# A change to a kernel

A Trainium2 kernel in Tile for eight cores. Each change is traced through the code before it is run; then its result is given, and at the end why.

## The inputs

From the reference program:

~~~python
kernel_name = 'mk_flamingo_gated_d1_seqx_r4_378b94'
~~~

The reference program's inputs, by name, type and shape, before any split over the cores:

~~~text
x: bfloat16 [16, 256, 256]
ctx_1024: bfloat16 [16, 256, 256]
g_xattn: bfloat16 [1]
g_ffn: bfloat16 [1]
L0_xattn_gamma_media: bfloat16 [256]
L0_xattn_beta_media: bfloat16 [256]
L0_xattn_gamma_lat: bfloat16 [256]
L0_xattn_beta_lat: bfloat16 [256]
L0_xattn_Wq: bfloat16 [256, 1024]
L0_xattn_bq: bfloat16 [1024]
L0_xattn_Wkv: bfloat16 [256, 2048]
L0_xattn_bkv: bfloat16 [2048]
L0_xattn_Wo: bfloat16 [1024, 256]
L0_xattn_bo: bfloat16 [256]
L0_ffn_Wg: bfloat16 [256, 8]
L0_ffn_bg: bfloat16 [8]
L0_ffn_W1: bfloat16 [8, 256, 1024]
L0_ffn_b1: bfloat16 [8, 1024]
L0_ffn_W2: bfloat16 [8, 1024, 256]
L0_ffn_b2: bfloat16 [8, 256]
~~~

## The kernel

This version passes the check below.

~~~python
import numpy as np
from concourse import bass, mybir
AF = mybir.ActivationFunctionType
OP = mybir.AluOpType
AX = mybir.AxisListType
BF = mybir.dt.bfloat16
F32 = mybir.dt.float32
EPS = 1e-5
H, DH, D, INNER, E, F = 8, 128, 256, 1024, 8, 1024
def input_shard_spec():
    s = (("core_a", "core_b", "hbm"), None, None)
    return {"x": s, "ctx_1024": s}
def kernel(tc, ins, outs):
    nc = tc.nc
    ins = {k: v[(slice(None),) * len(v.shape)] for k, v in ins.items()}
    x, ctx = ins["x"], ins["ctx_1024"]
    Wq, Wkv, Wo = ins["L0_xattn_Wq"], ins["L0_xattn_Wkv"], ins["L0_xattn_Wo"]
    W1, W2 = ins["L0_ffn_W1"], ins["L0_ffn_W2"]
    out = outs[0][:, :, :]
    ident_np = np.eye(128, dtype=np.float32)
    ident_d = nc.inline_tensor(ident_np, name="ident_c")
    iota_d = nc.inline_tensor(np.tile(np.arange(8, dtype=np.float32), (128, 1)), name="iota8_c")
    with (
        tc.sbuf_pool(name="const", bufs=1) as cp,
        tc.sbuf_pool(name="work", bufs=2) as wp,
    ):
        def load_tokens(src, name):
            t = cp.tile([128, 4, D], BF, name=name)
            v = src.flatten_outer_dims().rearrange("(n p) d -> p n d", p=128)
            nc.sync.dma_start(out=t[:], in_=v)
            return t
        xt = load_tokens(x, "xt")
        ct = load_tokens(ctx, "ct")
        ident = cp.tile([128, 128], F32, name="ident")
        nc.scalar.dma_start(out=ident[:], in_=ident_d[:])
        rows = cp.tile([128, 128], BF, name="rows")
        nc.vector.memset(rows[:], 0.0)
        R = {}
        r0 = 0
        for nm, n in (("L0_xattn_gamma_media", 2), ("L0_xattn_beta_media", 2), ("L0_xattn_gamma_lat", 2),
                      ("L0_xattn_beta_lat", 2), ("L0_xattn_bq", 8), ("L0_xattn_bkv", 16), ("L0_ffn_b1", 64)):
            src = ins[nm]
            src = src.flatten() if len(src.shape) > 1 else src
            nc.scalar.dma_start(out=rows[r0:r0 + n, :], in_=src.rearrange("(n p) -> n p", p=128))
            R[nm] = r0
            r0 += n
        wq = cp.tile([128, 2, INNER], BF, name="wq")
        nc.sync.dma_start(out=wq[:], in_=Wq.rearrange("(k p) n -> p k n", p=128))
        wkv = cp.tile([128, 2, 2 * INNER], BF, name="wkv")
        nc.sync.dma_start(out=wkv[:], in_=Wkv.rearrange("(k p) n -> p k n", p=128))
        wo = cp.tile([128, 8, D], BF, name="wo")
        nc.sync.dma_start(out=wo[:], in_=Wo.rearrange("(k p) n -> p k n", p=128))
        bo = cp.tile([1, D], BF, name="bo")
        nc.scalar.dma_start(out=bo[:], in_=ins["L0_xattn_bo"].rearrange("(o n) -> o n", o=1))
        ga = cp.tile([128, 2], BF, name="ga")
        nc.scalar.dma_start(out=ga[:, 0:1], in_=ins["g_xattn"].rearrange("(o n) -> o n", o=1).broadcast_to([128, 1]))
        nc.scalar.dma_start(out=ga[:, 1:2], in_=ins["g_ffn"].rearrange("(o n) -> o n", o=1).broadcast_to([128, 1]))
        bg = cp.tile([128, E], BF, name="bg")
        nc.scalar.dma_start(out=bg[:], in_=ins["L0_ffn_bg"].rearrange("(o n) -> o n", o=1).broadcast_to([128, E]))
        wg = cp.tile([128, 2, E], BF, name="wg")
        nc.scalar.dma_start(out=wg[:], in_=ins["L0_ffn_Wg"].rearrange("(k p) n -> p k n", p=128))
        b2 = cp.tile([E, D], BF, name="b2")
        nc.scalar.dma_start(out=b2[:], in_=ins["L0_ffn_b2"])
        iota8 = cp.tile([128, E], F32, name="iota8")
        nc.scalar.dma_start(out=iota8[:], in_=iota_d[:])
        w1, w2 = [], []
        for e in range(E):
            a = cp.tile([128, 2, F], BF, name=f"w1_{e}")
            nc.sync.dma_start(out=a[:], in_=W1[e].rearrange("(k p) n -> p k n", p=128))
            w1.append(a)
            b = cp.tile([128, 8, D], BF, name=f"w2_{e}")
            nc.sync.dma_start(out=b[:], in_=W2[e].rearrange("(k p) n -> p k n", p=128))
            w2.append(b)
        identb = cp.tile([128, 128], BF, name="identb")
        nc.vector.tensor_copy(identb[:], ident[:])
        ones = cp.tile([1, 128], BF, name="ones")
        nc.vector.memset(ones[:], 1.0)
        tg = cp.tile([128, 2], F32, name="tg")
        nc.scalar.activation(tg[:], ga[:], AF.Tanh)
        wgf = cp.tile([128, 2, E], F32, name="wgf")
        nc.gpsimd.tensor_copy(wgf[:], wg[:])
        bgf = cp.tile([128, E], F32, name="bgf")
        nc.gpsimd.tensor_copy(bgf[:], bg[:])
        cols = cp.tile([128, 128], F32, name="cols")
        x2 = cp.tile([128, 4, D], F32, name="x2")
        scale = DH ** -0.5
        def stats(src, mul, add, tag):
            st = wp.tile([128, 6], F32, name="st", bufs=4)
            nc.vector.bn_stats(st[:], src)
            mv = wp.tile([128, 2], F32, name="mv", bufs=4)
            nc.vector.bn_aggr(mv[:], st[:])
            r = wp.tile([128, 1], F32, name="rs", bufs=4)
            nc.vector.tensor_scalar(r[:], mv[:, 1:2], mul, add, OP.mult, OP.add)
            nc.scalar.activation(r[:], r[:], AF.Ln)
            nc.scalar.activation(r[:], r[:], AF.Exp, scale=-0.5)
            return mv, r
        with tc.sbuf_pool(name="att", bufs=1) as ap_, tc.sbuf_pool(name="awork", bufs=2) as awp:
            kvT = ap_.tile([128, 2, 1024], BF, name="kvT")
            qT = ap_.tile([128, H, 512], BF, name="qT")
            kT = ap_.tile([128, H, 1024], BF, name="kT")
            vv = ap_.tile([128, 8, INNER], BF, name="vv")
            oT = ap_.tile([128, H, 512], BF, name="oT")
            with tc.psum_pool(name="ps_a", bufs=2) as pp:
                pc = pp.tile([128, 128], BF, name="pt", tag="pt")
                nc.tensor.transpose(pc[:], rows[:], identb[:])
                nc.vector.tensor_copy(cols[:], pc[:])
                cs = cp.tile([128, 8], F32, name="cs")
                nc.vector.tensor_scalar(cs[:], cols[:, R["L0_xattn_bq"]:R["L0_xattn_bq"] + 8], scale, None, OP.mult)
                def col(nm, i):
                    return cols[:, R[nm] + i:R[nm] + i + 1]
                for b in range(2):
                    for which, src in (("lat", xt), ("media", ct)):
                        xh = wp.tile([128, 2, D], BF, name="xh", bufs=4)
                        for i in range(2):
                            n = 2 * b + i
                            if which == "lat":
                                mv, r = stats(src[:, n, :], 1.0 + EPS, EPS * EPS, "l")
                            else:
                                mv, r = stats(src[:, n, :], 1.0, EPS, "m")
                            nc.vector.tensor_scalar(xh[:, i, :], src[:, n, :], mv[:, 0:1], r[:], OP.subtract, OP.mult)
                        for k in range(2):
                            pt = pp.tile([128, 256], BF, name="pt", tag="pt")
                            for i in range(2):
                                nc.tensor.transpose(pt[:, i * 128:(i + 1) * 128], xh[:, i, k * 128:(k + 1) * 128], identb[:])
                            o = b * 512 + (256 if which == "lat" else 0)
                            nc.vector.tensor_scalar(kvT[:, k, o:o + 256], pt[:], col(f"L0_xattn_gamma_{which}", k),
                                                    col(f"L0_xattn_beta_{which}", k), OP.mult, OP.add)
            with (
                tc.psum_pool(name="ps_mm", bufs=2) as pmm,
                tc.psum_pool(name="ps_sim", bufs=3) as psim,
                tc.psum_pool(name="ps_pt", bufs=2) as ppt,
                tc.psum_pool(name="ps_o", bufs=1) as po,
            ):
                lat2 = kvT[:].rearrange("p k (b t) -> p k b t", b=2)
                flip = [0]
                def evac(dst, src, bias):
                    flip[0] ^= 1
                    if bias is None:
                        if flip[0]:
                            nc.scalar.copy(dst, src)
                        else:
                            nc.vector.tensor_copy(dst, src)
                    else:
                        if flip[0]:
                            nc.scalar.activation(dst, src, AF.Identity, bias=bias)
                        else:
                            nc.vector.tensor_scalar(dst, src, bias, None, OP.add)
                def proj_v(jt):
                    for c in range(2):
                        p = pmm.tile([128, 512], F32, name="mm", tag="mm")
                        for k in range(2):
                            nc.tensor.matmul(p[:], kvT[:, k, jt * 128:(jt + 1) * 128],
                                             wkv[:, k, INNER + c * 512:INNER + (c + 1) * 512], start=k == 0, stop=k == 1)
                        evac(vv[:, jt, c * 512:(c + 1) * 512], p[:], None)
                def proj_qk(h):
                    p = pmm.tile([128, 512], F32, name="mm", tag="mm")
                    for k in range(2):
                        nc.tensor.matmul(p[:], wq[:, k, h * 128:(h + 1) * 128], lat2[:, k, :, 256:512],
                                         start=k == 0, stop=k == 1)
                    nc.vector.tensor_scalar(qT[:, h, :], p[:], scale, cs[:, h:h + 1], OP.mult, OP.add)
                    for b in range(2):
                        p = pmm.tile([128, 512], F32, name="mm", tag="mm")
                        for k in range(2):
                            nc.tensor.matmul(p[:], wkv[:, k, h * 128:(h + 1) * 128], kvT[:, k, b * 512:(b + 1) * 512],
                                             start=k == 0, stop=k == 1)
                        evac(kT[:, h, b * 512:(b + 1) * 512], p[:], col("L0_xattn_bkv", h))
                def attend(b, h):
                    pt = ppt.tile([128, 4, 256], BF, name="ptT", tag="ptT")
                    for it in range(2):
                        s = psim.tile([128, 512], F32, name="sim", tag="sim")
                        q0 = b * 256 + it * 128
                        nc.tensor.matmul(s[:], qT[:, h, q0:q0 + 128], kT[:, h, b * 512:(b + 1) * 512], start=True, stop=True)
                        nm = wp.tile([128, 1], F32, name="nm", bufs=4)
                        nc.vector.tensor_reduce(nm[:], s[:], AX.X, OP.max, negate=True)
                        P = awp.tile([128, 512], BF, name="P", bufs=4)
                        sm = wp.tile([128, 1], F32, name="sm", bufs=4)
                        nc.scalar.activation(P[:], s[:], AF.Exp, bias=nm[:], accum_out=sm[:])
                        Pn = awp.tile([128, 512], BF, name="Pn", bufs=4)
                        rc = wp.tile([128, 1], F32, name="rc", bufs=4)
                        nc.vector.reciprocal(rc[:], sm[:])
                        nc.gpsimd.tensor_scalar(Pn[:], P[:], rc[:], None, OP.mult)
                        for j in range(4):
                            nc.tensor.transpose(pt[:, j, it * 128:(it + 1) * 128], Pn[:, j * 128:(j + 1) * 128], identb[:])
                    PT = awp.tile([128, 4, 256], BF, name="PT", bufs=3)
                    nc.vector.tensor_copy(PT[:], pt[:])
                    o = po.tile([128, 256], F32, name="o", tag="o")
                    for j in range(4):
                        nc.tensor.matmul(o[:], vv[:, b * 4 + j, h * 128:(h + 1) * 128], PT[:, j, :], start=j == 0, stop=j == 3)
                    nc.vector.tensor_scalar(oT[:, h, b * 256:(b + 1) * 256], o[:], col("L0_xattn_bkv", 8 + h), None, OP.add)
                def project_out(n):
                    p = pmm.tile([128, 512], F32, name="mm", tag="mm")
                    nc.tensor.matmul(p[:, 0:256], ones[:], bo[:], start=True, stop=False)
                    for h in range(H):
                        nc.tensor.matmul(p[:, 0:256], oT[:, h, n * 128:(n + 1) * 128], wo[:, h, :], start=False, stop=h == 7)
                    nc.vector.scalar_tensor_tensor(x2[:, n, :], p[:, 0:256], tg[:, 0:1], xt[:, n, :], OP.mult, OP.add)
                for jt in range(4):
                    proj_v(jt)
                for h in range(H):
                    proj_qk(h)
                    attend(0, h)
                    if h % 2 == 1:
                        proj_v(4 + h // 2)
                project_out(0)
                project_out(1)
                for h in range(H):
                    attend(1, h)
                project_out(2)
                project_out(3)
        with tc.sbuf_pool(name="ffn", bufs=1) as fp:
            xn = fp.tile([128, 4, D], F32, name="xn")
            xnT = fp.tile([128, 2, 512], F32, name="xnT")
            xnTb = fp.tile([128, 2, 512], BF, name="xnTb")
            wts = fp.tile([128, 4, E], F32, name="wts")
            acc = fp.tile([128, 4, D], F32, name="acc")
            with tc.psum_pool(name="ps_g", bufs=2) as pg:
                for n in range(4):
                    mv, r = stats(x2[:, n, :], 1.0, EPS, "f")
                    nc.vector.tensor_scalar(xn[:, n, :], x2[:, n, :], mv[:, 0:1], r[:], OP.subtract, OP.mult)
                    for k in range(2):
                        t = pg.tile([128, 128], F32, name="tt", tag="tt")
                        nc.tensor.transpose(t[:], xn[:, n, k * 128:(k + 1) * 128], ident[:])
                        nc.vector.tensor_copy(xnT[:, k, n * 128:(n + 1) * 128], t[:])
                        nc.scalar.copy(xnTb[:, k, n * 128:(n + 1) * 128], t[:])
                    g = pg.tile([128, E], F32, name="g", tag="g")
                    for k in range(2):
                        nc.tensor.matmul(g[:], xnT[:, k, n * 128:(n + 1) * 128], wgf[:, k, :], start=k == 0, stop=k == 1)
                    gs = wp.tile([128, E], F32, name="gs")
                    nc.vector.tensor_tensor(gs[:], g[:], bgf[:], OP.add)
                    nc.vector.tensor_scalar(gs[:], gs[:], 1.0 / (1.0 + 1e-6), None, OP.mult)
                    mx = wp.tile([128, 8], F32, name="mx")
                    ix = wp.tile([128, 8], mybir.dt.uint32, name="ix")
                    nc.vector.max(mx[:], gs[:])
                    nc.vector.max_index(ix[:], mx[:], gs[:])
                    ixf = wp.tile([128, 2], F32, name="ixf")
                    nc.vector.tensor_copy(ixf[:], ix[:, 0:2])
                    ev = wp.tile([128, 1], F32, name="ev")
                    nc.vector.tensor_tensor(ev[:], mx[:, 1:2], mx[:, 0:1], OP.subtract)
                    nc.scalar.activation(ev[:], ev[:], AF.Exp)
                    a = wp.tile([128, 2], F32, name="aw")
                    nc.vector.tensor_scalar(a[:, 1:2], ev[:], 1.0, None, OP.add)
                    nc.vector.reciprocal(a[:, 0:1], a[:, 1:2])
                    nc.vector.tensor_tensor(a[:, 1:2], a[:, 0:1], ev[:], OP.mult)
                    o1 = wp.tile([128, E], F32, name="o1")
                    nc.vector.tensor_scalar(o1[:], iota8[:], ixf[:, 0:1], a[:, 0:1], OP.is_equal, OP.mult)
                    o2 = wp.tile([128, E], F32, name="o2")
                    nc.vector.tensor_scalar(o2[:], iota8[:], ixf[:, 1:2], a[:, 1:2], OP.is_equal, OP.mult)
                    nc.vector.tensor_tensor(wts[:, n, :], o1[:], o2[:], OP.add)
                    wb = wp.tile([128, E], BF, name="wb")
                    nc.vector.tensor_copy(wb[:], wts[:, n, :])
                    wT = pg.tile([E, 128], BF, name="wT", tag="wT")
                    nc.tensor.transpose(wT[:], wb[:], identb[:])
                    wTs = wp.tile([E, 128], BF, name="wTs")
                    nc.vector.tensor_copy(wTs[:], wT[:])
                    pb = pg.tile([128, D], F32, name="pb", tag="pb")
                    nc.tensor.matmul(pb[:], wTs[:], b2[:], start=True, stop=True)
                    nc.vector.tensor_copy(acc[:, n, :], pb[:])
            with (
                tc.psum_pool(name="ps_h", bufs=4) as ph,
                tc.psum_pool(name="ps_y", bufs=4) as py,
            ):
                for e in range(E):
                    hT = wp.tile([128, 8, 512], BF, name="hT", bufs=2)
                    for m in range(8):
                        p = ph.tile([128, 512], F32, name="hp", tag="hp")
                        for k in range(2):
                            nc.tensor.matmul(p[:], w1[e][:, k, m * 128:(m + 1) * 128], xnTb[:, k, :], start=k == 0, stop=k == 1)
                        nc.scalar.activation(hT[:, m, :], p[:], AF.Silu, bias=col("L0_ffn_b1", e * 8 + m))
                    for n in range(4):
                        y = py.tile([128, D], F32, name="y", tag="y")
                        for m in range(8):
                            nc.tensor.matmul(y[:], hT[:, m, n * 128:(n + 1) * 128], w2[e][:, m, :], start=m == 0, stop=m == 7)
                        nc.vector.scalar_tensor_tensor(acc[:, n, :], y[:], wts[:, n, e:e + 1], acc[:, n, :], OP.mult, OP.add)
            mine = fp.tile([128, 4, D], BF, name="mine")
            every = fp.tile([128, 8, 4, D], BF, name="every")
            for n in range(4):
                nc.vector.scalar_tensor_tensor(mine[:, n, :], acc[:, n, :], tg[:, 1:2], x2[:, n, :], OP.mult, OP.add)
            with tc.collective(replica_groups=[list(range(8))], shared_outs=[every[:]], sems=1) as cc:
                (recv,) = cc.sems
                cc.remote_dma_broadcast_einops(every[:], mine[:], remote_sem=recv, repeat="R p n f -> S p R n f")
                cc.wait_inc(recv, 16, acquire=[every[:]])
            ov = out.flatten_outer_dims().rearrange("(r n p) d -> p (r n) d", p=128, n=4)
            nc.sync.dma_start(out=ov, in_=every[:].rearrange("p r n d -> p (r n) d"))
~~~

## The check

Each version is built for the chip and then run in the instruction-level simulator with its race detector on. The run must end, and the outputs must be finite and agree with the reference within bounds. A version can fail by a data race, a semaphore race, a deadlock, NaN or inf, wrong values, a read of memory that it has not written, or a refusal by the build. The simulator fills memory that was never written with NaN and refuses most reads of bytes that still belong to an earlier tile. Tile gives a tile its slot at its first write; tiles of one tag take their slots in the order in which the code first writes them, while other ready work may be reordered; a deadlock over slots is found when the kernel is built.

## Change 1, to the kernel above

~~~diff
--- before.py
+++ after.py
@@ -19,6 +19,13 @@
     out = outs[0][:, :, :]
     ident_np = np.eye(128, dtype=np.float32)
     ident_d = nc.inline_tensor(ident_np, name="ident_c")
+    F16 = mybir.dt.float16
+    iota1_d = nc.inline_tensor(np.tile(np.arange(1, 513, dtype=np.float16), (128, 1)), name="iota1_c")
+    tri_d = nc.inline_tensor(np.triu(np.ones((128, 128), np.float32), 1), name="tri_c")
+    tt = np.arange(128)
+    wrapA_d = nc.inline_tensor((tt[:, None] % 16 == tt[None, :] % 16).astype(np.float32), name="wrapA_c")
+    wrapB_d = nc.inline_tensor((tt[:, None] // 16 == np.arange(8)[None, :]).astype(np.float32), name="wrapB_c")
+    e512_d = nc.inline_tensor(np.tile(1024.0 * np.arange(8, dtype=np.float32), (128, 1)), name="e512_c")
     iota_d = nc.inline_tensor(np.tile(np.arange(8, dtype=np.float32), (128, 1)), name="iota8_c")
     with (
         tc.sbuf_pool(name="const", bufs=1) as cp,
@@ -63,6 +70,16 @@
         nc.scalar.dma_start(out=b2[:], in_=ins["L0_ffn_b2"])
         iota8 = cp.tile([128, E], F32, name="iota8")
         nc.scalar.dma_start(out=iota8[:], in_=iota_d[:])
+        iota1 = cp.tile([128, 512], F16, name="iota1")
+        nc.scalar.dma_start(out=iota1[:], in_=iota1_d[:])
+        tri = cp.tile([128, 128], F32, name="tri")
+        nc.scalar.dma_start(out=tri[:], in_=tri_d[:])
+        wrapA = cp.tile([128, 128], F32, name="wrapA")
+        nc.scalar.dma_start(out=wrapA[:], in_=wrapA_d[:])
+        wrapB = cp.tile([128, 8], F32, name="wrapB")
+        nc.scalar.dma_start(out=wrapB[:], in_=wrapB_d[:])
+        e512 = cp.tile([128, 8], F32, name="e512")
+        nc.scalar.dma_start(out=e512[:], in_=e512_d[:])
         w1, w2 = [], []
         for e in range(E):
             a = cp.tile([128, 2, F], BF, name=f"w1_{e}")
@@ -76,7 +93,11 @@
         ones = cp.tile([1, 128], BF, name="ones")
         nc.vector.memset(ones[:], 1.0)
         tg = cp.tile([128, 2], F32, name="tg")
-        nc.scalar.activation(tg[:], ga[:], AF.Tanh)
+        nc.scalar.preload_act_table_set("natural_log_exp_and_others")
+        nc.scalar.activation(tg[:], ga[:], AF.Exp, scale=2.0)
+        nc.vector.tensor_scalar(tg[:], tg[:], 1.0, None, OP.add)
+        nc.vector.reciprocal(tg[:], tg[:])
+        nc.vector.tensor_scalar(tg[:], tg[:], -2.0, 1.0, OP.mult, OP.add)
         wgf = cp.tile([128, 2, E], F32, name="wgf")
         nc.gpsimd.tensor_copy(wgf[:], wg[:])
         bgf = cp.tile([128, E], F32, name="bgf")
@@ -178,7 +199,7 @@
                         Pn = awp.tile([128, 512], BF, name="Pn", bufs=4)
                         rc = wp.tile([128, 1], F32, name="rc", bufs=4)
                         nc.vector.reciprocal(rc[:], sm[:])
-                        nc.gpsimd.tensor_scalar(Pn[:], P[:], rc[:], None, OP.mult)
+                        nc.vector.tensor_scalar(Pn[:], P[:], rc[:], None, OP.mult)
                         for j in range(4):
                             nc.tensor.transpose(pt[:, j, it * 128:(it + 1) * 128], Pn[:, j * 128:(j + 1) * 128], identb[:])
                     PT = awp.tile([128, 4, 256], BF, name="PT", bufs=3)
@@ -208,72 +229,157 @@
                 project_out(3)
         with tc.sbuf_pool(name="ffn", bufs=1) as fp:
             xn = fp.tile([128, 4, D], F32, name="xn")
+            xnb = fp.tile([128, 4, D], BF, name="xnb")
             xnT = fp.tile([128, 2, 512], F32, name="xnT")
-            xnTb = fp.tile([128, 2, 512], BF, name="xnTb")
-            wts = fp.tile([128, 4, E], F32, name="wts")
-            acc = fp.tile([128, 4, D], F32, name="acc")
-            with tc.psum_pool(name="ps_g", bufs=2) as pg:
+            xb = fp.tile([128, 4, D], F32, name="xb")
+            w12 = fp.tile([128, 4, 2], F32, name="w12")
+            pos1 = fp.tile([128, 4, E], F32, name="pos1")
+            cnt = fp.tile([128, E], mybir.dt.int32, name="cnt")
+            idx = fp.tile([128, 64], mybir.dt.uint16, name="idx")
+            trib = fp.tile([128, 128], BF, name="trib")
+            nc.gpsimd.tensor_copy(trib[:], tri[:])
+            onesb = fp.tile([128, 128], BF, name="onesb")
+            nc.gpsimd.memset(onesb[:], 1.0)
+            OH = fp.tile([128, 4, 2, E], F32, name="OH")
+            M = fp.tile([128, 4, E], BF, name="M")
+            with tc.psum_pool(name="ps_g", bufs=1) as pg:
+                g = pg.tile([128, 4, E], F32, name="g")
                 for n in range(4):
                     mv, r = stats(x2[:, n, :], 1.0, EPS, "f")
                     nc.vector.tensor_scalar(xn[:, n, :], x2[:, n, :], mv[:, 0:1], r[:], OP.subtract, OP.mult)
+                    nc.gpsimd.tensor_copy(xnb[:, n, :], xn[:, n, :])
+                    t = pg.tile([128, 2, 128], F32, name="tt", tag="tt", bufs=2)
                     for k in range(2):
-                        t = pg.tile([128, 128], F32, name="tt", tag="tt")
-                        nc.tensor.transpose(t[:], xn[:, n, k * 128:(k + 1) * 128], ident[:])
-                        nc.vector.tensor_copy(xnT[:, k, n * 128:(n + 1) * 128], t[:])
-                        nc.scalar.copy(xnTb[:, k, n * 128:(n + 1) * 128], t[:])
-                    g = pg.tile([128, E], F32, name="g", tag="g")
+                        nc.tensor.transpose(t[:, k, :], xn[:, n, k * 128:(k + 1) * 128], ident[:])
+                    nc.scalar.copy(xnT[:, :, n * 128:(n + 1) * 128], t[:])
                     for k in range(2):
-                        nc.tensor.matmul(g[:], xnT[:, k, n * 128:(n + 1) * 128], wgf[:, k, :], start=k == 0, stop=k == 1)
-                    gs = wp.tile([128, E], F32, name="gs")
-                    nc.vector.tensor_tensor(gs[:], g[:], bgf[:], OP.add)
-                    nc.vector.tensor_scalar(gs[:], gs[:], 1.0 / (1.0 + 1e-6), None, OP.mult)
-                    mx = wp.tile([128, 8], F32, name="mx")
-                    ix = wp.tile([128, 8], mybir.dt.uint32, name="ix")
-                    nc.vector.max(mx[:], gs[:])
-                    nc.vector.max_index(ix[:], mx[:], gs[:])
-                    ixf = wp.tile([128, 2], F32, name="ixf")
-                    nc.vector.tensor_copy(ixf[:], ix[:, 0:2])
-                    ev = wp.tile([128, 1], F32, name="ev")
-                    nc.vector.tensor_tensor(ev[:], mx[:, 1:2], mx[:, 0:1], OP.subtract)
-                    nc.scalar.activation(ev[:], ev[:], AF.Exp)
-                    a = wp.tile([128, 2], F32, name="aw")
-                    nc.vector.tensor_scalar(a[:, 1:2], ev[:], 1.0, None, OP.add)
-                    nc.vector.reciprocal(a[:, 0:1], a[:, 1:2])
-                    nc.vector.tensor_tensor(a[:, 1:2], a[:, 0:1], ev[:], OP.mult)
-                    o1 = wp.tile([128, E], F32, name="o1")
-                    nc.vector.tensor_scalar(o1[:], iota8[:], ixf[:, 0:1], a[:, 0:1], OP.is_equal, OP.mult)
-                    o2 = wp.tile([128, E], F32, name="o2")
-                    nc.vector.tensor_scalar(o2[:], iota8[:], ixf[:, 1:2], a[:, 1:2], OP.is_equal, OP.mult)
-                    nc.vector.tensor_tensor(wts[:, n, :], o1[:], o2[:], OP.add)
-                    wb = wp.tile([128, E], BF, name="wb")
-                    nc.vector.tensor_copy(wb[:], wts[:, n, :])
+                        nc.tensor.matmul(g[:, n, :], xnT[:, k, n * 128:(n + 1) * 128], wgf[:, k, :], start=k == 0, stop=k == 1)
+                gs = fp.tile([128, 4, E], F32, name="gs")
+                nc.vector.tensor_tensor(gs[:], g[:], bgf[:, None, :].broadcast_to([128, 4, E]), OP.add)
+                nc.vector.tensor_scalar(gs[:], gs[:], 1.0 / (1.0 + 1e-6), None, OP.mult)
+                mx = fp.tile([128, 4, 8], F32, name="mx")
+                ix = fp.tile([128, 4, 8], mybir.dt.uint32, name="ix")
+                for n in range(4):
+                    nc.vector.max(mx[:, n, :], gs[:, n, :])
+                for n in range(4):
+                    nc.vector.max_index(ix[:, n, :], mx[:, n, :], gs[:, n, :])
+                ixf = fp.tile([128, 4, 2], F32, name="ixf")
+                nc.vector.tensor_copy(ixf[:], ix[:, :, 0:2])
+                nc.vector.tensor_tensor(OH[:], iota8[:, None, None, :].broadcast_to([128, 4, 2, E]),
+                                        ixf[:, :, :, None].broadcast_to([128, 4, 2, E]), OP.is_equal)
+                nc.vector.tensor_tensor(M[:], OH[:, :, 0, :], OH[:, :, 1, :], OP.add)
+                C = pg.tile([128, 4, E], F32, name="C")
+                N = pg.tile([128, E], F32, name="N")
+                for n in range(4):
+                    nc.tensor.matmul(N[:], onesb[:], M[:, n, :], start=n == 0, stop=n == 3)
+                for n in range(4):
+                    for n2 in range(n):
+                        nc.tensor.matmul(C[:, n, :], onesb[:], M[:, n2, :], start=n2 == 0, stop=False)
+                    nc.tensor.matmul(C[:, n, :], trib[:], M[:, n, :], start=n == 0, stop=True)
+                nc.vector.tensor_scalar(cnt[:], N[:], 1.0, None, OP.max)
+                nc.vector.scalar_tensor_tensor(pos1[:], C[:], 1.0, M[:], OP.add, OP.mult)
+                ev = fp.tile([128, 4, 1], F32, name="ev")
+                nc.vector.tensor_tensor(ev[:], mx[:, :, 1:2], mx[:, :, 0:1], OP.subtract)
+                nc.scalar.activation(ev[:], ev[:], AF.Exp)
+                dn = fp.tile([128, 4, 1], F32, name="dn")
+                nc.vector.tensor_scalar(dn[:], ev[:], 1.0, None, OP.add)
+                nc.vector.reciprocal(w12[:, :, 0:1], dn[:])
+                nc.vector.tensor_tensor(w12[:, :, 1:2], w12[:, :, 0:1], ev[:], OP.mult)
+                nc.vector.tensor_scalar(w12[:], w12[:], tg[:, 1:2], None, OP.mult)
+                sl = fp.tile([128, 4, E], F32, name="sl")
+                nc.vector.scalar_tensor_tensor(sl[:], C[:], 2.0, e512[:, None, :].broadcast_to([128, 4, E]), OP.mult, OP.add)
+                so = fp.tile([128, 4, 2, E], F32, name="so")
+                nc.vector.tensor_tensor(so[:], OH[:], sl[:, :, None, :].broadcast_to([128, 4, 2, E]), OP.mult)
+                s12 = fp.tile([128, 4, 2], F32, name="s12")
+                nc.vector.tensor_reduce(s12[:], so[:], AX.X, OP.add)
+                rb = fp.tile([128, 4, 2, 8], F32, name="rb")
+                nc.vector.tensor_tensor(rb[:], wrapB[:, None, None, :].broadcast_to([128, 4, 2, 8]),
+                                        s12[:, :, :, None].broadcast_to([128, 4, 2, 8]), OP.mult)
+                pi = pg.tile([128, 64], F32, name="pi")
+                nc.tensor.matmul(pi[:], wrapA[:], rb[:].rearrange("p a b c -> p (a b c)"), start=True, stop=True)
+                nc.vector.tensor_copy(idx[:], pi[:])
+                wo2 = fp.tile([128, 4, 2, E], F32, name="wo2")
+                nc.vector.tensor_tensor(wo2[:], OH[:], w12[:, :, :, None].broadcast_to([128, 4, 2, E]), OP.mult)
+                wb = fp.tile([128, 4, E], BF, name="wb")
+                nc.vector.tensor_tensor(wb[:], wo2[:, :, 0, :], wo2[:, :, 1, :], OP.add)
+                for n in range(4):
                     wT = pg.tile([E, 128], BF, name="wT", tag="wT")
-                    nc.tensor.transpose(wT[:], wb[:], identb[:])
+                    nc.tensor.transpose(wT[:], wb[:, n, :], identb[:])
                     wTs = wp.tile([E, 128], BF, name="wTs")
                     nc.vector.tensor_copy(wTs[:], wT[:])
                     pb = pg.tile([128, D], F32, name="pb", tag="pb")
                     nc.tensor.matmul(pb[:], wTs[:], b2[:], start=True, stop=True)
-                    nc.vector.tensor_copy(acc[:, n, :], pb[:])
+                    nc.vector.tensor_tensor(xb[:, n, :], pb[:], x2[:, n, :], OP.add)
+            EN = mybir.EngineType
+            _, vals = nc.values_load_multi_w_load_instructions(cnt[0:1, 0:E], engines=[EN.PE, EN.Activation, EN.DVE], min_val=1, max_val=512, skip_runtime_bounds_check_because="counts of 512 tokens, clamped to at least 1")
+            ms = []
+            pe_s = [nc.tensor.shape_register(i) for i in range(E)]
+            ac_s = [nc.scalar.shape_register(i) for i in range(E)]
+            dp_s = [nc.vector.shape_register(i) for i in range(E)]
+            dx_s = [nc.vector.shape_register(E + i) for i in range(E)]
+            dy_s = [nc.vector.shape_register(2 * E + i) for i in range(E)]
+            moves = {"pe": [], "act": [], "dve": []}
+            for i in range(0, E, 4):
+                moves["pe"].append(nc.tensor.move_shape(pe_s[i:i + 4], [[(1, vals[j])] for j in range(i, i + 4)]))
+                moves["act"].append(nc.scalar.move_shape(ac_s[i:i + 4], [[(1, vals[j])] for j in range(i, i + 4)]))
+                moves["dve"].append(nc.vector.move_shape(dp_s[i:i + 4], [[(1, vals[j])] for j in range(i, i + 4)]))
+                moves["dve"].append(nc.vector.move_shape(dx_s[i:i + 4], [[(1, vals[j]), (512, 2)] for j in range(i, i + 4)]))
+                moves["dve"].append(nc.vector.move_shape(dy_s[i:i + 4], [[(2, vals[j]), (1, 2)] for j in range(i, i + 4)]))
+            def after(bi, eng):
+                for m in moves[eng]:
+                    tc.add_manual_dep(bi.ins, m.ins.name, mybir.DependencyInfo(mybir.DependencyClass.NoSync, mybir.DependencyReason.DATA), reason="shape")
+            yall = fp.tile([128, E, 512, 2], BF, name="yall")
+            nc.gpsimd.memset(yall[:].rearrange("p e s k -> p (e s k)").bitcast(mybir.dt.uint32), 0)
+            mine = fp.tile([128, 4, D], BF, name="mine")
+            every = fp.tile([128, 8, 4, D], BF, name="every")
             with (
-                tc.psum_pool(name="ps_h", bufs=4) as ph,
-                tc.psum_pool(name="ps_y", bufs=4) as py,
+                tc.psum_pool(name="ps_x", bufs=1) as px,
+                tc.psum_pool(name="ps_h", bufs=3) as ph,
+                tc.psum_pool(name="ps_y", bufs=1) as py,
             ):
                 for e in range(E):
+                    xg = px.tile([128, 2, 512], F32, name="xg", tag="xg")
+                    Ps = []
+                    for n in range(4):
+                        Pm = wp.tile([128, 512], BF, name="Pm", bufs=8)
+                        after(nc.vector.tensor_scalar(Pm[:].shape_from_register(dp_s[e]), iota1[:].shape_from_register(dp_s[e]),
+                                                pos1[:, n, e:e + 1], None, OP.is_equal), "dve")
+                        Ps.append(Pm)
+                    for k in range(2):
+                        for n in range(4):
+                            after(nc.tensor.matmul(xg[:, k, :].shape_from_register(pe_s[e]), xnb[:, n, k * 128:(k + 1) * 128],
+                                             Ps[n][:].shape_from_register(pe_s[e]), start=n == 0, stop=n == 3), "pe")
+                    xs = wp.tile([128, 2, 512], BF, name="xs", bufs=2)
+                    after(nc.vector.tensor_copy(xs[:].shape_from_register(dx_s[e]), xg[:].shape_from_register(dx_s[e])), "dve")
                     hT = wp.tile([128, 8, 512], BF, name="hT", bufs=2)
                     for m in range(8):
                         p = ph.tile([128, 512], F32, name="hp", tag="hp")
                         for k in range(2):
-                            nc.tensor.matmul(p[:], w1[e][:, k, m * 128:(m + 1) * 128], xnTb[:, k, :], start=k == 0, stop=k == 1)
-                        nc.scalar.activation(hT[:, m, :], p[:], AF.Silu, bias=col("L0_ffn_b1", e * 8 + m))
-                    for n in range(4):
-                        y = py.tile([128, D], F32, name="y", tag="y")
+                            after(nc.tensor.matmul(p[:].shape_from_register(pe_s[e]), w1[e][:, k, m * 128:(m + 1) * 128],
+                                             xs[:, k, :].shape_from_register(pe_s[e]), start=k == 0, stop=k == 1), "pe")
+                        after(nc.scalar.activation(hT[:, m, :].shape_from_register(ac_s[e]), p[:].shape_from_register(ac_s[e]),
+                                             AF.Silu, bias=col("L0_ffn_b1", e * 8 + m)), "act")
+                    y = py.tile([128, 2, 512], F32, name="y", tag="y")
+                    for dm in range(2):
                         for m in range(8):
-                            nc.tensor.matmul(y[:], hT[:, m, n * 128:(n + 1) * 128], w2[e][:, m, :], start=m == 0, stop=m == 7)
-                        nc.vector.scalar_tensor_tensor(acc[:, n, :], y[:], wts[:, n, e:e + 1], acc[:, n, :], OP.mult, OP.add)
-            mine = fp.tile([128, 4, D], BF, name="mine")
-            every = fp.tile([128, 8, 4, D], BF, name="every")
-            for n in range(4):
-                nc.vector.scalar_tensor_tensor(mine[:, n, :], acc[:, n, :], tg[:, 1:2], x2[:, n, :], OP.mult, OP.add)
+                            after(nc.tensor.matmul(y[:, dm, :].shape_from_register(pe_s[e]), w2[e][:, m, dm * 128:(dm + 1) * 128],
+                                             hT[:, m, :].shape_from_register(pe_s[e]), start=m == 0, stop=m == 7), "pe")
+                    after(nc.vector.tensor_copy(yall[:, e].rearrange("p s k -> p (s k)").shape_from_register(dy_s[e]),
+                                          y[:].shape_from_register(dx_s[e])), "dve")
+            yg = fp.tile([128, 4, 2, 128, 2], BF, name="yg")
+            with tc.psum_pool(name="ps_c", bufs=2) as pcb:
+                for hf in range(2):
+                    nc.gpsimd.indirect_copy(yg[:, 2 * hf:2 * hf + 2].rearrange("p n c t k -> p (n c t) k"),
+                                            yall[:].rearrange("p e s k -> p (e s) k"), idx[:, hf * 32:(hf + 1) * 32],
+                                            i_know_this_is_slow=True)
+                for n in range(4):
+                    pt = pcb.tile([128, 2, D], BF, name="ct", tag="ct")
+                    for c in range(2):
+                        for k in range(2):
+                            nc.tensor.transpose(pt[:, c, k * 128:(k + 1) * 128], yg[:, n, c, :, k], identb[:])
+                    t1 = wp.tile([128, D], F32, name="t1")
+                    nc.vector.scalar_tensor_tensor(t1[:], pt[:, 0, :], w12[:, n, 0:1], xb[:, n, :], OP.mult, OP.add)
+                    nc.vector.scalar_tensor_tensor(mine[:, n, :], pt[:, 1, :], w12[:, n, 1:2], t1[:], OP.mult, OP.add)
             with tc.collective(replica_groups=[list(range(8))], shared_outs=[every[:]], sems=1) as cc:
                 (recv,) = cc.sems
                 cc.remote_dma_broadcast_einops(every[:], mine[:], remote_sem=recv, repeat="R p n f -> S p R n f")
~~~

### Trace

1. Inventory, in diff order.
- Inline constants: `iota1` (1..512, fp16), `tri`, `wrapA`, `wrapB`, `e512` (1024·e), each with a `cp` tile and a load on the scalar queue.
- `tg`: Tanh becomes Exp, add, reciprocal, affine, behind `preload_act_table_set`.
- `Pn` moves from gpsimd to vector.
- Router: batched over n, in `ps_g` with bufs=1; new `OH`, `M`, `C`, `N`, `pos1`, `cnt`, `idx`, `w12`, `xb`.
- Counts go to registers and to shape registers on PE, ACT and DVE; `after` adds ordering edges.
- Experts: gather by matmul into `xg`, hidden into `hp`, output `y`, packed into `yall`.
- Combine: `indirect_copy` into `yg`, transposes into `ct`, two fused operations into `mine`. The collective is unchanged.

2. Gate. The chain gives exp(2g), +1, 1/(·), then −2·(·)+1, which is 1−2/(e^{2g}+1) = tanh g. The first operation writes `tg` from `ga` and the other three rewrite it in place, as tracked tile accesses. Column 0 is still read by `project_out`, and column 1 is now read by `nc.vector.tensor_scalar(w12[:], w12[:], tg[:, 1:2], ...)`. The function is preserved.

3. `Pn` on vector: bf16 in, fp32 per-partition scalar, SBUF on both sides. The operands are legal, and `rc` is written by the preceding `reciprocal`, a dependency that Tile synchronizes.

4. PSUM of `ps_g`: g 1, tt 2, C 1, N 1, pi 1, wT 1, pb 1, which is 8 banks of 8. The attention pools closed before it. The expert stage: `xg` is 2·512·4 = 4096 B, 2 banks; hp 3; `y` 2; total 7. `ct` is 2·256·2 = 1024 B, one bank, with two buffers, after those pools close. Everything fits.

5. Do several accumulation groups in one bank clear each other? `g[:, n, :]` is k=0 (start) then k=1 (stop) before n+1 begins. For C: n=0 is one `trib` matmul with start; n=1 is `onesb` on M0 (start), then `trib` on M1; n=3 is three `onesb`, the first with start, then `trib`. Groups run one after the other on disjoint columns. The Trainium skill (PSUM) says that `first_mm` clears bits over the bank but not data, so finished columns keep their sums. TensorE matmuls also start and complete in program order. The suspicion ends there.

6. Positions. `np.triu(..., 1)` has tri[t', t]=1 for t'<t, so C is the number of earlier chosen tokens, including previous blocks through `onesb`. `pos1=(C+1)*M` is 0 for unchosen tokens and 1..512 for chosen ones. `iota1` starts at 1, so 0 never matches; integers to 512 are exact in fp16, and 0 or 1 in `M` is exact in bf16. `scalar_tensor_tensor(pos1, C, 1.0, M)` has one tensor input in PSUM, as VectorE requires; `sl` likewise pairs `C` with SBUF `e512`.

7. Empty expert: `cnt` is max(N,1). With N=0 one column of `Pm` is made, all zeros; it flows through as finite data and no token refers to it. Count 512 gives a full bank per k, legal for a matmul.

8. Unwritten bytes. With count c, `Pm` has columns 0..c−1 written, the `xg` matmuls read exactly those, and `xs` copies `[(1, c), (512, 2)]`, that is c columns from each k half. `hp`, `hT` and `y` use c columns too. `yall` gets `[(2, c), (1, 2)]`: element 2s+k, paired with source 512k+s. For c=3: source 0,1,2,512,513,514; destination 0,2,4,1,3,5. That agrees if the first pair is innermost; the reverse order would still pair the same elements. The remainder of `yall` is filled by the gpsimd memset of 8·512·2·2 = 16384 B as 4096 uint32 words, ordered before the DVE writes as an overlapping tile access.

9. Could an instruction use a shape register before `move_shape` sets it? `after(...)` ties each dynamic instruction to every move on its own engine; each engine's registers are set once and never rewritten (PE 8, ACT 8, DVE 24). The loads read `cnt`, written by VectorE. How the builder tracks that load and how many shape registers exist lie outside the printed lines; the Trainium skill does not say.

10. Expert algebra. `xg` = xnbᵀ·P: [token, d] against [token, slot] gives [d, slot]. `w1` contracts d in two halves, and `w2[e][:, m, dm*128:...]` contracts f in eight. `y` is [d in dm, slot]. Silu keeps its per-partition bias. The two k groups of `xg` and the two dm groups of `y` sit in different banks. `Pm` has 8 slots at 4 per expert, `xg` and `y` one each: the next expert's first write waits for a VectorE copy that depends only on the current expert. No cycle appears.

11. Indices. `s12` = 2·C + 1024·e at the chosen expert, at most 7168+1022 = 8190, within uint16 and exact in fp32. `pi[t', (n,c,j)]` sums only t = 16j + t'%16, so column j at partition residue r carries token 16j+r, replicated in each 16-partition group. One half uses 32 columns × 16 = 512 indices, equal to 2·2·128 output pairs. A token at expert 3, position 5 gives 3082 = 3·1024+10, the flat element offset of that pair.

12. Does `indirect_copy` count elements or pairs? The view is `p (e s) k`, 4096 pairs; if it counted pairs, 8190 would exceed the view. Both the factor 2.0 and the 1024 step agree with element offsets inside the 8192-element row. The defining lines are not printed, so this remains a residual risk, not a finding.

13. Combine. `yg[:, n, c, :, k]` is [d, 128 tokens] with step 2 as the input only; the output is `pt[:, c, k*128:(k+1)*128]`, unit step and even length, so the 2-byte transposes land at their own addresses. Then `t1 = pt0·w12_0 + xb` and `mine = pt1·w12_1 + t1`. `xb` = (gated weights)·b2 + x2, and `wo2` reads `w12` after scaling by `tg`, so the gate applies once to b2 and once to the expert terms. The old `acc·tg + x2` is reproduced with bf16 rounding of `y`.

14. Operands and space. The tensor_tensor forms have at most three free dims, `[4, 2, 8]`, with zero-step broadcasts on inputs only. gpsimd touches SBUF only. All inputs start at partition 0, so no pair starts in different quadrants. The `ffn` additions (16 KiB `yall`, 4 KiB `yg`) replace roughly 52 KiB of closed attention tiles; the sum is below the limit.

15. Weighing. No printed line yields a certain fault. The riskiest new access is the `indirect_copy` of `yall`; the memset with `[(2, vals[j]), (1, 2)]` covers its data, and `scalar_tensor_tensor(sl, C, 2.0, e512)` is consistent with element offsets. What remains is the unseen index unit and shape-register behaviour; a wrong unit would show as out of bounds or wrong values. The forecast is a pass.

Verdict before the run: it passes the check (chance of passing: 75 in 100).

### Result

The version passed the check.

## Why change 1 passed

A near version read memory that it had not written, or went out of bounds:

~~~text
concourse.bass_interp.WorkerFailure: Worker process crashed during simulation: 1 (exit code 1), 2 (exit code 1), 3 (exit code 1), 4 (exit code 1), 5 (exit code 1), 6 (exit code 1), 7 (exit code 1), 8 (exit code 1)
Worker 1 raised RuntimeError: Attempt to read data for sbuf tensor yall_1399 (id: 297) accessed memory that's potentially conflicting with
- kT_200 (line 121, id: 49)
- vv_201 (line 122, id: 50)
(The other workers' errors are in this exception's `raised`, and on stderr.)
~~~

From that version to this one:

~~~diff
--- before.py
+++ after.py
@@ -330,4 +330,5 @@
                     tc.add_manual_dep(bi.ins, m.ins.name, mybir.DependencyInfo(mybir.DependencyClass.NoSync, mybir.DependencyReason.DATA), reason="shape")
             yall = fp.tile([128, E, 512, 2], BF, name="yall")
+            nc.gpsimd.memset(yall[:].rearrange("p e s k -> p (e s k)").bitcast(mybir.dt.uint32), 0)
             mine = fp.tile([128, 4, D], BF, name="mine")
             every = fp.tile([128, 8, 4, D], BF, name="every")
~~~

The riskiest access is the `indirect_copy`, whose source operand is all of `yall` (`p (e s) k`), while the experts write only the first `cnt` slots of each: `yall[:, e]...shape_from_register(dy_s[e])`. With 512 tokens choosing two of eight experts, 1024 of the 4096 slots are chosen (an empty expert adds one dummy slot), so about three quarters of the buffer is never written by expert code. No index needs to point there: the operand as a whole is declared read.

The line that keeps it right is `nc.gpsimd.memset(yall[:]...bitcast(mybir.dt.uint32), 0)`, which writes all 4096 words, 16384 B per partition, before the DVE copies. It makes `yall` the owner of all its bytes.

The near version differs only by that line. Its message says that a read of `yall_1399` met memory "potentially conflicting with" `kT_200` and `vv_201`: the closed attention pool's tiles lay in those bytes and the unwritten slots still belonged to them. The deciding rule comes from that message and the stated check: bytes belong to an earlier tile until the new tile writes them. The rest holds because dynamic reads use the same counts as the writes, and the indices come from the chosen slots.

The trace in hindsight. Step 8 decided it: "The remainder of `yall` is filled by the gpsimd memset", 4096 uint32 words, and step 15 names the `indirect_copy` as the risk with that line. It did not say that the near loss is ownership by `kT` and `vv`. Incomplete: step 14, "replace roughly 52 KiB of closed attention tiles": the `att` tiles alone are 4+8+16+16+8 = 52 KiB, but `awork` adds 4+4+6 = 14 KiB, so 66 KiB closed. The pass settles steps 9 and 12 as far as the simulator goes: shape registers and the element-offset index unit rested on unprinted lines. Nothing about the chip follows.

To carry over. When a buffer is filled by run-time counts in bytes that a closed pool used and then read through a whole-buffer indexed operand, check for a write that covers every byte, not only the indexed ones.
